# A change to a kernel

A Trainium2 kernel in raw Bass. Each change is traced through the code before it is run; then its result is given, and at the end why.

## The inputs

From the reference program:

~~~python
kernel_name = 'mk_decoder_preln_d1_seqx_r8_83f4bb'
~~~

The reference program's inputs, by name, type and shape:

~~~text
x: float32 [64, 64, 128]
ctx_768: float32 [64, 64, 96]
L0_attn_key: float32 [4, 256, 128]
L0_attn_value: float32 [4, 256, 128]
L0_attn_in_proj_weight: float32 [384, 128]
L0_attn_out_proj_weight: float32 [128, 128]
L0_xattn_Wq: float32 [128, 128]
L0_xattn_bq: float32 [128]
L0_xattn_Wk: float32 [96, 128]
L0_xattn_bk: float32 [128]
L0_xattn_Wv: float32 [96, 128]
L0_xattn_bv: float32 [128]
L0_xattn_W1: float32 [128, 256]
L0_xattn_b1: float32 [256]
L0_xattn_W2: float32 [256, 128]
L0_xattn_b2: float32 [128]
L0_ffn_wq: float32 [128, 128]
L0_ffn_wk: float32 [128, 128]
L0_ffn_wv: float32 [128, 128]
L0_ffn_wo: float32 [128, 128]
L0_ffn_w_router: float32 [128, 8]
L0_ffn_wg: float32 [8, 128, 384]
L0_ffn_wu: float32 [8, 128, 384]
L0_ffn_wd: float32 [8, 384, 128]
L0_ffn_g1: float32 [128]
L0_ffn_g2: float32 [128]
~~~

## The kernel

This version passes the check below. Parts that the changes do not touch are left out, as marked.

~~~python
from contextlib import ExitStack
import numpy as np
import concourse.bass as bass
from concourse import mybir
F32 = mybir.dt.float32
BF16 = mybir.dt.bfloat16
I32 = mybir.dt.int32
ALU = mybir.AluOpType
ACT = mybir.ActivationFunctionType
AX = mybir.AxisListType
P = 128
BATCH, SEQ, E, CE = 64, 64, 128, 96
HEADS, D = 16, 8
TOKENS = BATCH * SEQ
TILE, SUB = 512, 4
TILES = TOKENS // TILE
SUBS = TOKENS // P
EXPERTS, HIDDEN = 8, 384
HC = HIDDEN // P
FF = 256
W_GATE, W_UP, W_DOWN = 0, HIDDEN, 2 * HIDDEN
W_ALL = W_DOWN + HC * E
USED = (2 * TOKENS + EXPERTS * (P - 1)) // P
BLOCKS = USED + 1
UNROLL = 8
DUMMIES = USED - 2 * TOKENS // P
REGION = TOKENS // P + 1
ROW = E + 2
HELD = 4
SCALE = float(D) ** -0.5
VW = HEADS * (D + 1)
HALF = HEADS // 2
SLOTS = 4
GROUPS = HEADS // SLOTS
ROWS = P // GROUPS
QUARTER = P // 4
BANKS = 4
C_ID, C_ROT, C_LOW, C_COS, C_SIN, C_MASK, C_IOTA, C_BLK = 0, 128, 256, 384, 448, 512, 576, 584
C_ROW = C_BLK + BLOCKS
C_PAD = C_ROW + 2 * SUBS
C_ALL = C_PAD + EXPERTS + DUMMIES
N_FIRST_LOADS, N_LOADS = 3, 18
MOVED = 2 * SUB * 16
def slot_row(c):
    h, d = divmod(c, D)
    return h // SLOTS * ROWS + d * SLOTS + h % SLOTS
def by_slot(w):
    return w.rearrange("p (g k d) -> p g d k", g=GROUPS, d=D)
def in_slots(w):
    return w.rearrange("p (g d k) -> p g d k", g=GROUPS, d=D)
def constants():
# ... lines 52 to 64 left out
    c[:, C_COS:C_COS + SEQ] = np.tile(np.repeat(np.cos(emb).T, SLOTS, axis=0), (GROUPS, 1))
    c[:, C_SIN:C_SIN + SEQ] = np.tile(np.repeat(np.sin(emb).T, SLOTS, axis=0), (GROUPS, 1))
# ... lines 67 to 75 left out
SELF, CROSS, ROTARY = range(3)
KINDS = 3
JOBS = sorted(((t, k) for t in range(TILES) for k in range(KINDS)), key=lambda x: 3 * x[0] + 10 * x[1])
N_JOBS = len(JOBS)
TILE_OF, KIND_OF = [t for t, _ in JOBS], [k for _, k in JOBS]
JOB_OF = {x: n for n, x in enumerate(JOBS)}
DISTANCE = 4
assert all(JOB_OF[t, k + 1] - JOB_OF[t, k] >= DISTANCE for t in range(TILES) for k in range(KINDS - 1))
STEPS = {
    2: {SELF: (((), ("st",)), ((), ("ap",)), ((), ("xT",)), (("k",), ())),
        CROSS: (((), ("st",)), ((), ("ap", "cT")), ((), ("k",)), ((), ("xT",))),
        ROTARY: (((), ("st",)), ((), ("ap",)), ((), ("xT",)), (("k",), ("kr", "ap3")))},
    1: {SELF: ((("q",), ("v",)), ((), ()), ((), ()), ((), ())),
        CROSS: ((("q",), ("v",)), ((), ()), ((), ()), ((), ())),
        ROTARY: ((("q",), ("qr",)), ((), ("v",)), ((), ()), ((), ()))},
    -1: {SELF: (((), ()), (("oT",), ("wo",)), ((), ()), ((), ())),
         CROSS: (((), ()), (("oT",), ("h0",)), (("h1",), ()), (("ff",), ())),
         ROTARY: (((), ()), (("oT",), ("wo", "st2")), ((), ("ap2",)), ((), ("hT",)))},
    -2: {SELF: (((), ()), ((), ()), ((), ()), ((), ())),
         CROSS: (((), ()), ((), ()), ((), ()), ((), ())),
         ROTARY: (((), ("lg",)), ((), ("rk",)), ((), ("s0",)), ((), ("s1",)))},
    -3: {SELF: (((), ()), ((), ()), ((), ()), ((), ())),
         CROSS: (((), ()), ((), ()), ((), ()), ((), ())),
         ROTARY: (((), ()), ((), ("s2", "s3")), ((), ()), ((), ()))},
}
MOVES = ("s0", "s1", "s2", "s3")
NOT_ON_PE = ("st", "ap", "ap3", "st2", "ap2") + MOVES
def steps_at(n, p, place):
    for away in (-3, -2, -1, 1, 2):
        if 0 <= n + away < N_JOBS:
            for name in STEPS[away][KIND_OF[n + away]][p][place]:
                yield name, n + away
def first_steps():
    for name in ("st", "ap", "xT", "k", "q", "v"):
        yield name, 0
    for name in ("st", "ap", "xT", "k"):
        yield name, 1
def last_steps():
    last = N_JOBS - 1
    yield "lg", last - 1
    yield "s2", last - 2
    yield "s3", last - 2
    yield "oT", last
    yield "wo", last
    yield "rk", last - 1
    yield "st2", last
    yield "ap2", last
    for name in MOVES:
        yield name, last - 1
    for name in ("hT", "lg", "rk") + MOVES:
        yield name, last
def walk(steps, scores, shift, attend, exps):
    for n in range(N_JOBS):
        for p in range(SUB):
            following = (n, p + 1) if p < SUB - 1 else (n + 1, 0)
            if following[0] < N_JOBS:
                scores(*following)
                shift(*following)
            steps(steps_at(n, p, 0))
            if p > 0:
                attend(n, p - 1)
            elif n > 0:
                attend(n - 1, SUB - 1)
            exps(n, p)
            steps(steps_at(n, p, 1))
    attend(N_JOBS - 1, SUB - 1)
    steps(last_steps())
class Use:
    def __init__(self, c):
        self.c, self.bank = c, c % BANKS
    def filled(self):
        return self.c + 1
    def drained(self):
        return self.c // BANKS + 1
def count_uses():
    uses, norms = {}, {}
    def new(key):
        uses[key] = Use(len(uses))
    def steps(items):
        for name, n in items:
            if name in ("st", "st2"):
                norms[name, n] = len(norms) + 1
            if name not in NOT_ON_PE:
                new((name, n))
    def exps(n, p):
        for g in range(2):
            new(("tr", n, p, g))
# ... lines 163 to 165 left out
USES, NORMS = count_uses()
THIRDS = {m: 0 for m in range(-1, len(NORMS) + 1)}
# ... lines 168 to 170 left out
N_USES = len(USES)
def wait(eng, sem, value):
    if value > 0:
        eng.wait_ge(sem, value)
def build(nc, a, out):
    with ExitStack() as ctx:
        _build(nc, ctx, a, out)
def _build(nc, ctx, a, out):
    def sb(name, shape, dt=F32):
        return ctx.enter_context(nc.sbuf_tensor(name, shape, dt))
    def sem(name):
        return ctx.enter_context(nc.semaphore(name))
    const = sb("const", [P, C_ALL])
# ... lines 184 to 217 left out
    h1T = sb("h1T", [P, 2, TILE])
    hT = sb("hT", [P, TILE])
    qT = [sb(f"qT{r}", [P, TILE]) for r in range(2)]
    kS = [sb(f"kS{r}", [P, TILE]) for r in range(2)]
    room = [sb(f"room{r}", [P, HEADS * TILE]) for r in range(2)]
    xs = [room[0][:, HALF * TILE + t * TILE:HALF * TILE + (t + 1) * TILE].rearrange("p (s e) -> p s e", s=SUB)
          for t in range(TILES)]
    rope = room[1][:, HALF * TILE:(HALF + 4) * TILE].rearrange("p (k t) -> p k t", k=4)
    kbd = [room[r][:, 0:SLOTS * TILE].rearrange("p (h t) -> p h t", h=SLOTS) for r in range(2)]
    vbd = [sb(f"vbd{r}", [P, 2 * SUB * VW]) for r in range(2)]
    shifted = [sb(f"shifted{r}", [P, HEADS, SEQ]) for r in range(2)]
    probsT = [sb(f"probsT{r}", [P, HEADS // 2, P]) for r in range(2)]
    rmax = [sb(f"rmax{r}", [P, HEADS]) for r in range(2)]
    rden = [sb(f"rden{r}", [P, HEADS]) for r in range(2)]
    att = [sb(f"att{r}", [P, SUB, E]) for r in range(2)]
    ones = sb("ones", [P, P])
    warm = sb("warm", [P, 1])
    logits = sb("logits", [P, SUB, EXPERTS])
    top = sb("top", [P, 2, SUB])
    first_at = sb("first_at", [P, 2, SUB])
    less, keyed, second = [sb(name, [P, SUB, EXPERTS]) for name in ("less", "keyed", "second")]
    chosen = sb("chosen", [P, 2, SUB, EXPERTS])
    sel = sb("sel", [P, SUB, EXPERTS])
    carried = sb("carried", [P, SUB + 1, EXPERTS])
    at_expert = sb("at_expert", [P, 2, SUB, EXPERTS])
    pos_f = sb("pos_f", [P, 2, SUB])
    pos_i = [sb(f"pos_i{r}", [P, 2, SUB], I32) for r in range(2)]
    gap, w1st, wsum = [sb(name, [P, SUB]) for name in ("gap", "w1st", "wsum")]
    region_at = sb("region_at", [P, EXPERTS])
    last_row = sb("last_row", [P, EXPERTS])
    pad_at = sb("pad_at", [1, EXPERTS], I32)
    counts_i = sb("counts_i", [1, EXPERTS], I32)
    blocks_i = sb("blocks_i", [1, EXPERTS], I32)
    blocks_f = sb("blocks_f", [1, 4, EXPERTS])
    expert_at = sb("expert_at", [1, BLOCKS], I32)
    base_at = sb("base_at", [1, BLOCKS], I32)
    past = sb("past", [1, 2, BLOCKS, EXPERTS])
    past_sum = sb("past_sum", [1, 3, BLOCKS])
    pads = room[0][:, SLOTS * TILE:SLOTS * TILE + (EXPERTS + DUMMIES) * ROW].rearrange("p (k c) -> p k c", c=ROW)
    spare = room[1][:]
    def spare_pair(at, n):
        return [spare[:, at + r * n:at + (r + 1) * n] for r in range(2)]
    xb = [spare[:, r * ROW:(r + 1) * ROW] for r in range(UNROLL)]
    yb_at = UNROLL * ROW
    yb = [spare[:, yb_at + r * P:yb_at + (r + 1) * P] for r in range(UNROLL)]
    xbT_at = yb_at + UNROLL * P
    xbT = spare_pair(xbT_at, P)
    th, hh = [spare_pair(xbT_at + 2 * P + 2 * k * HIDDEN, HIDDEN) for k in range(2)]
# ... lines 266 to 269 left out
    moved_dram = nc.dram_tensor("moved_dram", [(EXPERTS * REGION + DUMMIES) * P, ROW], F32).ap()
    y_dram = nc.dram_tensor("y_dram", [2 * TOKENS + (EXPERTS + DUMMIES) * P, E], F32).ap()
    banks = ctx.enter_context(nc.psum_tensor("ps_s", [P, GROUPS, 512], F32))
    ps_s = banks[:, :, 0:SLOTS * SEQ].rearrange("p g (k s) -> p g k s", k=SLOTS)
    ring = [ctx.enter_context(nc.psum_tensor(f"ring{r}", [P, 512], F32)) for r in range(BANKS)]
# ... lines 275 to 293 left out
    ring_filled = sem("ring_filled")
    ring_drained = [sem(f"ring_drained{r}") for r in range(BANKS)]
# ... lines 296 to 306 left out
    sel_ready = sem("sel_ready")
    gap_ready = sem("gap_ready")
    weight_ready = sem("weight_ready")
    doubled = sem("doubled")
    rows_known = sem("rows_known")
# ... lines 312 to 314 left out
    pads_known = sem("pads_known")
# ... lines 316 to 319 left out
    y_stored = [sem(f"y_stored{r}") for r in range(UNROLL)]
    xbT_filled, xbT_copied = sem("xbT_filled"), sem("xbT_copied")
    gu_filled, tanh_ready, gated, h_ready = sem("gu_filled"), sem("tanh_ready"), sem("gated"), sem("h_ready")
    w_copied = sem("w_copied")
    y_filled, y_copied = sem("y_filled"), sem("y_copied")
    PARTS = 8
    y_loaded = [sem(f"y_loaded{t}") for t in range(PARTS)]
    first_added = sem("first_added")
    summed = sem("summed")
    stored = sem("stored")
    def used(*key):
        return USES[key]
    chain = [0]
    def in_turn(dve, ins):
        chain[0] += 1
        ins.then_inc(dve_chain, 1)
        dve.wait_ge(dve_chain, chain[0])
    def choose_dve(dve, n):
        V, t, u = nc.vector, TILE_OF[n], used("lg", n)
        iota = const[:, C_IOTA:C_IOTA + EXPERTS].unsqueeze(1).broadcast_to([P, SUB, EXPERTS])
        def wide(x):
            return x.unsqueeze(2).broadcast_to([P, SUB, EXPERTS])
        dve.wait_ge(ring_filled, u.filled())
        V.tensor_copy(logits[:], ring[u.bank][:, 0:SUB * EXPERTS].rearrange("p (s e) -> p s e", s=SUB))\
         .then_inc(ring_drained[u.bank], 1)
        dve.wait_ge(ring_drained[u.bank], u.drained())
        for k, src in enumerate((logits, second)):
            in_turn(dve, V.reduce_max(top[:, k, :], src[:], AX.X))
            in_turn(dve, V.tensor_tensor(less[:], src[:], wide(top[:, k, :]), ALU.is_lt))
            in_turn(dve, V.scalar_tensor_tensor(keyed[:], less[:], float(EXPERTS), iota, ALU.mult, ALU.add))
            in_turn(dve, V.tensor_reduce(first_at[:, k, :], keyed[:], AX.X, ALU.min))
            in_turn(dve, V.tensor_tensor(chosen[:, k], iota, wide(first_at[:, k, :]), ALU.is_equal))
            if k == 0:
                in_turn(dve, V.scalar_tensor_tensor(second[:], chosen[:, 0], -1e30, logits[:], ALU.mult, ALU.add))
        wait(dve, weight_ready, t)
        V.tensor_tensor(gap[:], top[:, 1, :], top[:, 0, :], ALU.subtract).then_inc(gap_ready, 1)
        V.tensor_copy(carried[:, 0, :], region_at[:] if t == 0 else carried[:, SUB, :])
        in_turn(dve, V.tensor_tensor(sel[:], chosen[:, 0], chosen[:, 1], ALU.add))
        for s in range(SUB):
            add = V.tensor_tensor(carried[:, s + 1, :], carried[:, s, :], sel[:, s, :], ALU.add)
            if s < SUB - 1:
                in_turn(dve, add)
            else:
                add.then_inc(sel_ready, 1)
    def place_dve(dve, n):
        V, t, u = nc.vector, TILE_OF[n], used("rk", n)
        dve.wait_ge(ring_filled, u.filled())
        rank = ring[u.bank][:, 0:SUB * EXPERTS].rearrange("p (s e) -> p s e", s=SUB)
        if t == TILES - 1:
            in_turn(dve, V.tensor_copy(last_row[:], ring[u.bank][:, SUB * EXPERTS:(SUB + 1) * EXPERTS]))
        V.tensor_tensor(at_expert[:], chosen[:], rank.unsqueeze(1).broadcast_to([P, 2, SUB, EXPERTS]), ALU.mult)\
         .then_inc(ring_drained[u.bank], 1)
        dve.wait_ge(ring_drained[u.bank], u.drained())
        in_turn(dve, V.reduce_sum(pos_f[:], at_expert[:], AX.X))
        r = t % 2
        wait(dve, rows_moved[r], MOVED * (t // 2))
        V.tensor_copy(pos_i[r][:], pos_f[:])
        rows = const[:, C_ROW:C_ROW + 2 * SUBS].rearrange("p (k s) -> p k s", k=2)[:, :, t * SUB:(t + 1) * SUB]
        V.tensor_copy(moved[r][:].bitcast(I32)[:, :, :, E], rows)
        dve.wait_ge(weight_ready, t + 1)
        in_turn(dve, V.tensor_scalar(wsum[:], w1st[:], 2.0, 2.0, ALU.mult, ALU.add))
        in_turn(dve, V.reciprocal(moved[r][:, 0, :, E + 1], wsum[:]))
        V.tensor_tensor(moved[r][:, 1, :, E + 1], w1st[:], moved[r][:, 0, :, E + 1], ALU.mult).then_inc(rows_known, 1)
    def tables_dve(dve):
        V = nc.vector
        V.tensor_copy(pad_at[:], last_row[0:1, :]).then_inc(pads_known, 1)
        in_turn(dve, V.tensor_scalar(counts_i[:], last_row[0:1, :], float(P - 1), None, ALU.add))
        in_turn(dve, V.tensor_scalar(blocks_i[:], counts_i[:], 7, None, ALU.logical_shift_right))
        in_turn(dve, V.tensor_copy(blocks_f[:, 3, :], blocks_i[:]))
        first = const[0:1, C_IOTA:C_IOTA + EXPERTS]
        in_turn(dve, V.scalar_tensor_tensor(blocks_f[:, 3, :], first, -float(REGION), blocks_f[:, 3, :],
                                            ALU.mult, ALU.add))
        a0, b0 = 3, 0
        for k in (1, 2, 4):
            V.tensor_copy(blocks_f[:, b0, 0:k], blocks_f[:, a0, 0:k])
            in_turn(dve, V.tensor_tensor(blocks_f[:, b0, k:], blocks_f[:, a0, k:], blocks_f[:, a0, 0:EXPERTS - k],
                                         ALU.add))
            a0, b0 = b0, 1 - b0
        ends = blocks_f[:, a0, :]
        in_turn(dve, V.tensor_scalar(blocks_f[:, 2, :], blocks_f[:, 3, :], -1.0, float(REGION), ALU.mult, ALU.add))
        block = const[0:1, C_BLK:C_BLK + BLOCKS]
        def wide(x):
            return x.unsqueeze(1).broadcast_to([1, BLOCKS, EXPERTS])
        in_turn(dve, V.tensor_tensor(past[:, 0], block.unsqueeze(2).broadcast_to([1, BLOCKS, EXPERTS]), wide(ends),
                                     ALU.is_ge))
        V.reduce_sum(past_sum[:, 0], past[:, 0], AX.X)
        in_turn(dve, V.tensor_tensor(past[:, 1], past[:, 0], wide(blocks_f[:, 2, :]), ALU.mult))
        in_turn(dve, V.reduce_sum(past_sum[:, 1], past[:, 1], AX.X))
        V.tensor_scalar(expert_at[:], past_sum[:, 0], float(EXPERTS - 1), float(W_ALL), ALU.min, ALU.mult)
        in_turn(dve, V.tensor_tensor(past_sum[:, 2], past_sum[:, 1], block, ALU.add))
        V.tensor_scalar(base_at[:], past_sum[:, 2], float(P), None, ALU.mult).then_inc(experts_known, 1)
    def blocks(step):
        for j in range(USED):
            step(*divmod(j, UNROLL))
    def later(eng, sem_, value):
        if value > 0:
            eng.wait_ge(sem_, value)
    def there(i, c):
        return 0 <= i * UNROLL + c < USED
# ... lines 419 to 422 left out
    def experts_sp(sp):
        sp.wait_ge(pads_known, 1)
        for e in range(EXPERTS):
            at = sp.value_load(pad_at[0:1, e:e + 1], min_val=0, max_val=(EXPERTS * REGION - 1) * P)
            sp.dma_start(moved_dram[bass.ds(at, P), :], pads[:, e, :]).then_inc(pads_stored, 16)
        sp.wait_ge(experts_known, 1)
        for r in range(2):
            sp.wait_ge(rows_moved[r], MOVED * TILES // 2)
        sp.wait_ge(pads_stored, 16 * (EXPERTS + DUMMIES))
        for j in range(USED):
# ... lines 433 to 444 left out
        for t in range(TILES):
            sp.wait_ge(summed, t + 1)
            sp.dma_start(out_t[t], residual[:, t * SUB:(t + 1) * SUB, :]).then_inc(stored, 16)
        sp.wait_ge(stored, 16 * TILES)
    def experts_pool(pool):
        G = nc.gpsimd
        for j in range(USED):
            r = j % UNROLL
            pool.wait_ge(y_copied, j + 1)
            G.indirect_dma_start(out=y_dram, in_=yb[r], in_offset=None,
                                 out_offset=bass.IndirectOffsetOnAxis(ap=xb[r].bitcast(I32)[:, E:E + 1], axis=0))\
             .then_inc(y_stored[r], 16)
    def experts_pe(pe):
# ... lines 458 to 460 left out
        def expert(i, c):
            j = i * UNROLL + c
            at = expert_at[0:1, j:j + 1]
            return pe.value_load(at, min_val=0, max_val=(EXPERTS - 1) * W_ALL)
        def weights(at, column, n):
            span = (EXPERTS - 1) * W_ALL + n
            return w_exp[:].rearrange("p x c -> p (x c)")[:, column:column + span][:, bass.ds(at, n)]
        def rows_T(i, c):
            r = c % UNROLL
            pe.wait_ge(xb_loaded[r], (i + c // UNROLL) * 16 + 16)
            later(pe, xbT_copied, i * UNROLL + c)
            nc.tensor.transpose(x_bank, xb[r][:, 0:E], ident).then_inc(xbT_filled, 1)
        def gate_up(i, c):
            j, r = i * UNROLL + c, c % 2
            pe.wait_ge(xbT_copied, j + 1)
            pe.wait_ge(w_copied, j + 1)
            later(pe, h_ready, j - 1)
            for bank, column in ((g_bank, W_GATE), (u_bank, W_UP)):
                for k in range(HC):
                    w = w_held[c % HELD][:, column + k * P:column + (k + 1) * P]
                    last = mm(bank[r][:, k * P:(k + 1) * P], w, xbT[r], start=True, stop=True)
            last.then_inc(gu_filled, 1)
        def down(i, c, e):
            j, r = i * UNROLL + c, c % 2
            pe.wait_ge(h_ready, j + 1)
            later(pe, y_copied, j - 1)
            for k in range(HC):
                last = mm(y_bank[r], hh[r][:, k * P:(k + 1) * P], weights(e, W_DOWN + k * E, E),
                          start=(k == 0), stop=(k == HC - 1))
            last.then_inc(y_filled, 1)
# ... lines 491 to 495 left out
        def step(i, c):
            e = expert(i, c)
            if there(i, c + 3):
                rows_T(i, c + 3)
            if there(i, c + 2):
                gate_up(i, c + 2)
            down(i, c, e)
        blocks(step)
    def experts_act(act):
        def hold_weights(i, c):
            j = i * UNROLL + c
            at = expert_at[0:1, j:j + 1]
            e = act.value_load(at, min_val=0, max_val=(EXPERTS - 1) * W_ALL)
            span = (EXPERTS - 1) * W_ALL + W_DOWN
            w = w_exp[:].rearrange("p x c -> p (x c)")[:, 0:span][:, bass.ds(e, W_DOWN)]
            later(act, gu_filled, j - HELD + 1)
            nc.scalar.activation(w_held[c % HELD], w, ACT.Copy).then_inc(w_copied, 1)
        def rows_out(i, c):
            j = i * UNROLL + c
            act.wait_ge(xbT_filled, j + 1)
            later(act, gu_filled, j - 1)
            nc.scalar.activation(xbT[c % 2], x_bank, ACT.Copy).then_inc(xbT_copied, 1)
        def tanh(i, c):
            j, r = i * UNROLL + c, c % 2
            act.wait_ge(gu_filled, j + 1)
            later(act, h_ready, j - 1)
            nc.scalar.activation(th[r], g_bank[r], ACT.Tanh, scale=0.5).then_inc(tanh_ready, 1)
        act.wait_ge(experts_known, 1)
        act.wait_ge(gate_up_ready, 1)
        for c in range(3):
            hold_weights(0, c)
# ... lines 527 to 531 left out
        def step(i, c):
            if there(i, c + 3):
                rows_out(i, c + 3)
                hold_weights(i, c + 3)
            if there(i, c + 2):
                tanh(i, c + 2)
        blocks(step)
    def experts_dve(dve):
        V = nc.vector
        def gate(i, c):
            j, r = i * UNROLL + c, c % 2
            dve.wait_ge(tanh_ready, j + 1)
            V.scalar_tensor_tensor(th[r], th[r], 1.0, g_bank[r], ALU.add, ALU.mult).then_inc(gated, 1)
            later(dve, y_filled, j - 1)
            dve.wait_ge(gated, j + 1)
            V.tensor_tensor(hh[r], th[r], u_bank[r], ALU.mult).then_inc(h_ready, 1)
        def copy_y(i, c):
            r = c % UNROLL
            dve.wait_ge(y_filled, i * UNROLL + c + 1)
            later(dve, y_stored[r], (i + c // UNROLL) * 16)
            V.tensor_scalar(yb[r], y_bank[c % 2], xb[r][:, E + 1:E + 2], None, ALU.mult).then_inc(y_copied, 1)
        gate(0, 0)
        gate(0, 1)
        def step(i, c):
            if there(i, c + 2):
                gate(i, c + 2)
            copy_y(i, c)
        blocks(step)
    def combine_dve(dve):
        V = nc.vector
        dve.wait_ge(base_ready, TILES)
        y0, y1 = y_both
        for t in range(TILES):
            sl = slice(t * SUB, (t + 1) * SUB)
            dve.wait_ge(y_loaded[t], 32)
            V.tensor_tensor(y0[:, sl, :], y0[:, sl, :], residual[:, sl, :], ALU.add).then_inc(first_added, 1)
            dve.wait_ge(first_added, t + 1)
            V.tensor_tensor(residual[:, sl, :], y0[:, sl, :], y1[:, sl, :], ALU.add).then_inc(summed, 1)
    block = ctx.enter_context(nc.Block())
    x_t = a["x"].rearrange("b q e -> (b q) e").rearrange("(t s p) e -> t p s e", s=SUB, p=P)
    c_t = a["ctx_768"].rearrange("b q e -> (b q) e").rearrange("(t s p) e -> t p s e", s=SUB, p=P)
    out_t = out.rearrange("b q e -> (b q) e").rearrange("(t s p) e -> t p s e", s=SUB, p=P)
    def column(name, lo=0):
        return a[name][lo:lo + P].rearrange("(p o) -> p o", o=1)
    def nothing(n, p):
        pass
    @block.sync
    def _(sp):
        def load_x(t):
            sp.dma_start(xs[t], x_t[t]).then_inc(x_loaded[t], 16)
        def load_ctx(t):
            if t >= 2:
                sp.wait_ge(ring_filled, used("cT", JOB_OF[t - 2, CROSS]).filled())
            sp.dma_start(cin[t % 2][:], c_t[t]).then_inc(ctx_loaded[t % 2], 16)
        first = [(w_given[:, 0:3, :], a["L0_attn_in_proj_weight"].rearrange("(k p) e -> p k e", p=P)),
# ... lines 587 to 589 left out
        for dst, src in first:
            sp.dma_start(dst, src).then_inc(first_loaded, 16)
        load_x(1)
        loads = [(w_given_f[:, 0, :], a["L0_ffn_wq"]), (w_given_f[:, 1, :], a["L0_ffn_wk"]),
# ... lines 594 to 604 left out
        for dst, src in loads:
            sp.dma_start(dst, src).then_inc(weights_loaded, 16)
        def spread_keys(n):
            r = n % 2
# ... lines 609 to 612 left out
            if KIND_OF[n] == ROTARY:
                sp.wait_ge(k_rotated, TILE_OF[n] + 1)
            else:
                u = used("k", n)
                sp.wait_ge(ring_drained[u.bank], u.drained())
            for k in range(SLOTS):
                sp.dma_start(kbd[r][k:P:SLOTS, k, :], kS[r][k:P:SLOTS, :]).then_inc(kbd_loaded[r], 16)
        def store_dummies():
            sp.wait_ge(pads_ready, 1)
            for k in range(DUMMIES):
                rows = (EXPERTS * REGION + k) * P
                sp.dma_start(moved_dram[rows:rows + P, :], pads[:, EXPERTS + k, :]).then_inc(pads_stored, 16)
        def load_experts():
            sp.dma_start(w_exp[:, :, W_GATE:W_UP], a["L0_ffn_wg"].rearrange("x p h -> p x h"))\
              .then_inc(experts_loaded, 16)
            sp.dma_start(w_exp[:, :, W_UP:W_DOWN], a["L0_ffn_wu"].rearrange("x p h -> p x h"))\
              .then_inc(experts_loaded, 16)
            for k in range(HC):
                sp.dma_start(w_exp[:, :, W_DOWN + k * E:W_DOWN + (k + 1) * E],
                             a["L0_ffn_wd"][:, k * P:(k + 1) * P, :].rearrange("x p e -> p x e"))\
                  .then_inc(experts_loaded, 16)
# ... lines 634 to 651 left out
    def _(pe):
        mm = nc.tensor.matmul
        setup = banks[:, 2, :].rearrange("p (k c) -> p k c", c=P)
        def setup_first():
            pe.wait_ge(first_loaded, 16 * N_FIRST_LOADS)
            for k in range(4):
                last = nc.tensor.transpose(setup[:, k, :], w_given[:, k, :], ident)
            last.then_inc(setup_filled, 1)
            pe.wait_ge(setup_drained, 1)
        def setup_rotated():
# ... lines 662 to 672 left out
            pe.wait_ge(setup_drained, 3)
        def transposes(ps_g, src, rows=P):
            for s in range(SUB):
                last = nc.tensor.transpose(ps_g[0:rows, s * P:(s + 1) * P], src[:, s, :], ident)
            return last
        def values(ps_g, src, w):
            halves = w.rearrange("p (k q d) -> p q k d", q=2, d=D)
            for b in range(2 * SUB):
                for q in range(2):
                    o = ps_g[SEQ * q:SEQ * q + SEQ, b * SEQ:(b + 1) * SEQ].rearrange("p (k d) -> p k d", d=D)
                    last = mm(o, src[:, b * SEQ:(b + 1) * SEQ], halves[:, q], start=True, stop=True)
            return last
        def drained(u):
            pe.wait_ge(ring_drained[u.bank], u.drained())
        def free(u):
            wait(pe, ring_drained[u.bank], u.drained() - 1)
        def use(name, n):
            if name in NOT_ON_PE:
# ... lines 691 to 694 left out
            if name == "xT":
                pe.wait_ge(normed, NORMS["st", n])
            elif name == "hT":
                pe.wait_ge(normed, NORMS["st2", n])
            elif name == "cT":
                pe.wait_ge(ctx_loaded[t % 2], 16 * (t // 2 + 1))
# ... lines 701 to 709 left out
            elif name == "rk":
                pe.wait_ge(sel_ready, t + 1)
                pe.wait_ge(pool_const, 2)
            else:
# ... lines 714 to 749 left out
            else:
# ... lines 751 to 753 left out
                last = mm(ps_g[:], w, (cT if kind == CROSS and name == "k" else xT)[:], start=True, stop=True)
            last.then_inc(ring_filled, 1)
        def scores(n, p):
            pair, r = n * SUB + p, n % 2
            causal = KIND_OF[n] != CROSS
            wait(pe, centered, pair)
            if causal:
                for j in range(GROUPS // 2):
# ... lines 762 to 766 left out
            if p == 0:
                pe.wait_ge(kbd_loaded[r], 16 * SLOTS * (n // 2 + 1))
                if KIND_OF[n] == ROTARY:
                    pe.wait_ge(q_rotated, TILE_OF[n] + 1)
                else:
                    drained(used("q", n))
# ... lines 773 to 779 left out
        def transpose_scores(n, p):
            pe.wait_ge(centered, n * SUB + p + 1)
            flat = shifted[p % 2][:].rearrange("p h k -> p (h k)")
            for g in range(2):
                u = used("tr", n, p, g)
                free(u)
                for k in range(4):
                    c = (4 * g + k) * P
                    last = nc.tensor.transpose(ring[u.bank][:, k * P:(k + 1) * P], flat[:, c:c + P], ident)
                last.then_inc(ring_filled, 1)
        def attend(n, p):
            r, u = n % 2, used("att", n, p)
# ... lines 792 to 796 left out
            for k in range(HEADS // 2):
                c = 2 * (D + 1) * k
                for quarter in range(4):
                    rows = slice(QUARTER * quarter, QUARTER * quarter + QUARTER)
                    at = (2 * p + quarter // 2) * VW + c
                    last = mm(ring[u.bank][rows, c:c + 2 * (D + 1)], probsT[p % 2][:, k, rows],
                              vbd[r][:, at:at + 2 * (D + 1)], start=True, stop=True)
            last.then_inc(ring_filled, 1)
        def steps(items):
            for name, n in items:
                use(name, n)
# ... lines 808 to 813 left out
        for r in range(BANKS):
            pe.wait_ge(ring_drained[r], (N_USES - r + BANKS - 1) // BANKS)
        experts_pe(pe)
    @block.scalar
    def _(act):
        def exps(n, p):
            pair = n * SUB + p
            if pair >= 2:
                act.wait_ge(ring_filled, used("att", *divmod(pair - 2, SUB)).filled())
            for g in range(2):
                u = used("tr", n, p, g)
                act.wait_ge(ring_filled, u.filled())
                nc.scalar.activation(probsT[p % 2][:, 4 * g:4 * g + 4, :],
                                     ring[u.bank][:].rearrange("p (k c) -> p k c", c=P), ACT.Exp, scale=SCALE)\
                  .then_inc(ring_drained[u.bank], 1)
        def apply(n):
            m, t, kind = NORMS["st", n], TILE_OF[n], KIND_OF[n]
            act.wait_ge(factors_ready, m)
            r = m % 2
            for s in range(SUB):
                bias = shift[r][:, 1 if kind == ROTARY else 0, s:s + 1]
                scale = (rboth if kind == ROTARY else rstd)[r][:, s:s + 1]
                last = nc.scalar.activation(xh[:, s, :], xs[t][:, s, :], ACT.Identity, bias=bias, scale=scale)
            last.then_inc(normed, 1)
        def apply_third(n):
            m, t = NORMS["st", n], TILE_OF[n]
            r = m % 2
            for s in range(SUB):
                last = nc.scalar.activation(fres[t % 4][:, s, :], xs[t][:, s, :], ACT.Identity,
                                            bias=shift[r][:, 0, s:s + 1], scale=rstd[r][:, s:s + 1])
            last.then_inc(third_rows, 1)
        def apply_rms(n):
            m, t = NORMS["st2", n], TILE_OF[n]
            act.wait_ge(factors_ready, m)
            wait(act, rows_moved[t % 2], MOVED * (t // 2))
            for s in range(SUB):
                last = nc.scalar.activation(hn[t % 2][:, s, :], hres[:, s, :], ACT.Copy, scale=rstd[m % 2][:, s:s + 1])
            last.then_inc(normed, 1)
        def values_out(u, n):
            act.wait_ge(ring_filled, u.filled())
            v = vbd[n % 2][:].rearrange("p (k c) -> p k c", c=2 * (D + 1))
            ps = ring[u.bank][:].rearrange("p (k c) -> p k c", c=D)
            for q in range(2):
                rows = slice(SEQ * q, SEQ * q + SEQ)
                last = nc.scalar.activation(v[rows, :, q * (D + 1):q * (D + 1) + D], ps[rows], ACT.Copy)
            last.then_inc(ring_drained[u.bank], 1)
        def use(name, n):
            kind, r = KIND_OF[n], n % 2
            if name == "ap":
                apply(n)
            elif name == "ap2":
                apply_rms(n)
            elif name == "ap3":
                apply_third(n)
            elif name == "rk":
                act.wait_ge(gap_ready, TILE_OF[n] + 1)
                nc.scalar.activation(w1st[:], gap[:], ACT.Exp).then_inc(weight_ready, 1)
            if name in MOVES or name in ("st", "ap", "ap3", "st2", "ap2", "wo", "ff", "lg", "rk", "qr", "kr") or (kind == ROTARY and name in ("q", "k")):
                return
            u = used(name, n)
            if name == "v":
                values_out(u, n)
                return
            if name == "k":
                wait(act, kbd_loaded[r], 16 * SLOTS * (n // 2))
            act.wait_ge(ring_filled, u.filled())
            ps_g = ring[u.bank]
            if name == "xT":
                ins = nc.scalar.activation(xT[:], ps_g[:], ACT.Copy)
            elif name == "cT":
                ins = nc.scalar.activation(cT[:], ps_g[0:CE, :], ACT.Copy)
            elif name == "oT" and kind == CROSS:
                ins = nc.scalar.activation(oT[:], ps_g[:], ACT.Identity, bias=cols[:, 2:3])
            elif name == "oT":
                ins = nc.scalar.activation(oT[:], ps_g[:], ACT.Copy)
            elif name == "hT":
# ... lines 890 to 896 left out
            elif name == "k":
                ins = (nc.scalar.activation(kS[r][:], ps_g[:], ACT.Identity, bias=bias_qk[:, 1:2]) if kind == CROSS
                       else nc.scalar.activation(kS[r][:], ps_g[:], ACT.Copy))
            ins.then_inc(ring_drained[u.bank], 1)
        def steps(items):
            for name, n in items:
                use(name, n)
        act.wait_ge(small_ready, 1)
        nc.scalar.activation(warm[:], small[:, 0:1], ACT.Exp)
        act.wait_ge(x_loaded[0], 16)
        first = first_steps()
        for name, n in first:
            use(name, n)
            if name == "ap":
                break
        act.wait_ge(setup_filled, 1)
        given = banks[:, 2, :].rearrange("p (k c) -> p k c", c=P)
        for k in range(2):
            nc.scalar.activation(in_slots(w_a[:, k, :]), by_slot(given[:, k, :]), ACT.Copy)
        nc.scalar.activation(w_a[:, 2:4, :], given[:, 2:4, :], ACT.Copy).then_inc(setup_drained, 1)
        act.wait_ge(pool_const, 1)
        steps(first)
        act.wait_ge(weights_loaded, 16 * N_LOADS)
        turned = banks[:, 2, 0:2 * P].rearrange("p (k c) -> p k c", c=P)
        act.wait_ge(setup_filled, 2)
        nc.scalar.activation(bias_qk[:], banks[:, 2, 2 * P:2 * P + 2], ACT.Copy)
        nc.scalar.activation(w_turned[:], turned, ACT.Copy).then_inc(setup_drained, 1)
        act.wait_ge(setup_filled, 3)
        nc.scalar.activation(w_f[:, 3:5, :], turned, ACT.Copy).then_inc(setup_drained, 1)
        walk(steps, nothing, nothing, nothing, exps)
        act.wait_ge(experts_loaded, 16 * (2 + HC))
        nc.scalar.activation(w_exp[:, :, 0:W_DOWN], w_exp[:, :, 0:W_DOWN], ACT.Copy, scale=cols[:, 6:7])\
          .then_inc(gate_up_ready, 1)
        experts_act(act)
    @block.vector
    def _(dve):
        V = nc.vector
        def shift_scores(n, p):
            pair = n * SUB + p
            dve.wait_ge(scores_ready, pair + 1)
            V.reduce_max(rmax[p % 2][:].rearrange("p (g k) -> p g k", g=GROUPS), ps_s, AX.X).then_inc(rmax_ready, 1)
            if pair >= 2:
                dve.wait_ge(ring_filled, used("tr", *divmod(pair - 2, SUB), 1).filled())
            dve.wait_ge(rmax_ready, pair + 1)
            V.tensor_tensor(shifted[p % 2][:].rearrange("p (g k) s -> p g k s", g=GROUPS), ps_s,
                            rmax[p % 2][:].rearrange("p (g k) -> p g k", g=GROUPS).unsqueeze(3)
                            .broadcast_to([P, GROUPS, SLOTS, SEQ]), ALU.subtract)\
             .then_inc(centered, 1)
        def normalise(n, p):
            r, u = n % 2, used("att", n, p)
            dve.wait_ge(ring_filled, u.filled())
            o = ring[u.bank][:, 0:VW].rearrange("p (h c) -> p h c", h=HEADS)
            V.reciprocal(rden[p % 2][:], o[:, :, D]).then_inc(rden_ready, 1)
            dve.wait_ge(rden_ready, n * SUB + p + 1)
            V.tensor_tensor(att[r][:, p, :].rearrange("p (h d) -> p h d", h=HEADS), o[:, :, 0:D],
                            rden[p % 2][:].unsqueeze(2).broadcast_to([P, HEADS, D]), ALU.mult)\
             .then_inc(ring_drained[u.bank], 1)
        def stats_of(m, src):
            wait(dve, mv_ready, m - 1)
            for s in range(SUB):
                last = V.bn_stats(stats[:, s, :], src[:, s, :])
            last.then_inc(stats_ready, 1)
            wait(dve, factors_ready, m - 2)
            dve.wait_ge(stats_ready, m)
            for s in range(SUB):
                last = V.bn_aggr(mv[m % 2][:, s, :], stats[:, s, :])
            last.then_inc(mv_ready, 1)
        def table(c):
            return const[:, c:c + SEQ].unsqueeze(1).broadcast_to([P, 2 * SUB, SEQ])
        def by_seq(ap):
            return ap.rearrange("p (b q) -> p b q", q=SEQ)
        def use(name, n):
            kind, t = KIND_OF[n], TILE_OF[n]
            if name == "st":
                if kind == SELF:
                    dve.wait_ge(x_loaded[t], 16)
                else:
                    u = used("wo" if kind == CROSS else "ff", JOB_OF[t, kind - 1])
                    dve.wait_ge(ring_drained[u.bank], u.drained())
                stats_of(NORMS["st", n], xs[t])
            elif name == "st2":
                u = used("wo", n)
                dve.wait_ge(ring_drained[u.bank], u.drained())
                stats_of(NORMS["st2", n], hres)
            elif name == "lg":
                choose_dve(dve, n)
            elif name == "rk":
                place_dve(dve, n)
            elif name in ("wo", "ff", "qr", "kr") or (kind == ROTARY and name in ("q", "k")):
                u = used(name, n)
                if name == "ff":
                    dve.wait_ge(b2_added, t + 1)
                elif name == "wo" and kind == ROTARY:
                    wait(dve, base_ready, t)
                    dve.wait_ge(third_rows, t + 1)
                elif name in ("q", "qr"):
                    wait(dve, q_rotated, t)
                elif name in ("k", "kr"):
                    wait(dve, k_rotated, t)
                dve.wait_ge(ring_filled, u.filled())
                ps_g = ring[u.bank]
                drained = ring_drained[u.bank]
                by_sub = ps_g[:].rearrange("p (s e) -> p s e", s=SUB)
                if name == "ff" or name == "wo" and kind == SELF:
                    V.tensor_tensor(xs[t], by_sub, xs[t], ALU.add).then_inc(drained, 1)
                elif name == "wo":
                    V.tensor_tensor(hres[:], by_sub, fres[t % 4][:], ALU.add).then_inc(drained, 1)
                else:
                    k = ("q", "qr", "k", "kr").index(name)
                    V.tensor_tensor(by_seq(rope[:, k, :]), by_seq(ps_g[:]), table(C_SIN if k % 2 else C_COS), ALU.mult)\
                     .then_inc(drained, 1)
        def steps(items):
            for name, n in items:
                use(name, n)
# ... lines 1011 to 1018 left out
        V.tensor_copy(identb[:], ident)
        V.tensor_copy(maskb[:], const[:, C_MASK:C_MASK + SEQ]).then_inc(casts_ready, 1)
        V.tensor_scalar(region_at[:], const[:, C_IOTA:C_IOTA + EXPERTS], float(REGION), None, ALU.mult)
        steps(first)
# ... lines 1023 to 1028 left out
        V.tensor_scalar(w_f[:, 2, :], w_f[:, 2, :], cols[:, 5:6], None, ALU.mult)
        V.tensor_scalar(w_r[:], w_r[:], cols[:, 6:7], None, ALU.mult).then_inc(const_ready, 1)
        shift_scores(0, 0)
        dve.wait_ge(pads_zero, 1)
        V.tensor_copy(pads.bitcast(I32)[:, :, E], const[:, C_PAD:C_PAD + EXPERTS + DUMMIES]).then_inc(pads_ready, 1)
        walk(steps, nothing, shift_scores, normalise, nothing)
        tables_dve(dve)
# ... lines 1036 to 1038 left out
    def _(pool):
        G = nc.gpsimd
# ... lines 1041 to 1046 left out
        count = [0]
        def step(out_, x, y, op, last=None):
            wait(pool, pool_step, count[0])
            ins = G.tensor_tensor(out_, x, y, op)
            ins.then_inc(pool_step, 1)
            count[0] = count[0] + 1
            if last is not None:
                pool.wait_ge(pool_step, count[0])
                pool.sem_inc(last, 1)
        def layer_norm(m, both):
            r = m % 2
            var, mean = mv[r][:, :, 1], mv[r][:, :, 0]
            pool.wait_ge(mv_ready, m)
            wait(pool, normed, m - 2)
            wait(pool, third_rows, THIRDS[m - 2])
            step(pt[:, 0, :], var, eps5, ALU.add)
            step(rstd[r][:], pt[:, 0, :], neg_half, ALU.pow)
# ... lines 1064 to 1073 left out
        def rms(m):
            r = m % 2
            var, mean = mv[r][:, :, 1], mv[r][:, :, 0]
            pool.wait_ge(mv_ready, m)
            wait(pool, normed, m - 2)
            wait(pool, third_rows, THIRDS[m - 2])
            step(pt[:, 0, :], mean, mean, ALU.mult)
            step(pt[:, 1, :], pt[:, 0, :], var, ALU.add)
            step(pt[:, 2, :], pt[:, 1, :], eps6, ALU.add)
            step(rstd[r][:], pt[:, 2, :], neg_half, ALU.pow, factors_ready)
        def use(name, n):
# ... lines 1085 to 1089 left out
            elif name == "ap" and kind == CROSS:
                pool.wait_ge(normed, NORMS["st", n])
                G.tensor_tensor(xs[t], xs[t], b2[:].unsqueeze(1).broadcast_to([P, SUB, E]),
                                ALU.add).then_inc(b2_added, 1)
            elif name == "ap2":
                G.tensor_tensor(xs[t], hres[:], xs[t], ALU.add).then_inc(base_ready, 1)
                pool.wait_ge(normed, NORMS["st2", n])
                wait(pool, rows_moved[t % 2], MOVED * (t // 2))
                G.tensor_copy(moved[t % 2][:, 1, :, 0:E], hn[t % 2]).then_inc(doubled, 1)
            elif name in MOVES:
                s = MOVES.index(name)
                pool.wait_ge(rows_known, t + 1)
                pool.wait_ge(doubled, t + 1)
                for k in range(2):
# ... lines 1104 to 1106 left out
            elif name in ("qr", "kr"):
                u = used(name, n)
                pool.wait_ge(ring_drained[u.bank], u.drained())
                if name == "kr":
                    wait(pool, kbd_loaded[r], 16 * SLOTS * (n // 2))
                    G.tensor_tensor(kS[r][:], rope[:, 2, :], rope[:, 3, :], ALU.add).then_inc(k_rotated, 1)
                else:
                    G.tensor_tensor(qT[r][:], rope[:, 0, :], rope[:, 1, :], ALU.add).then_inc(q_rotated, 1)
        def steps(items):
            for name, n in items:
                use(name, n)
# ... lines 1118 to 1140 left out
INPUTS = ["x", "ctx_768", "L0_attn_in_proj_weight", "L0_attn_out_proj_weight",
# ... lines 1142 to 1145 left out
def kernel(**inputs):
# ... lines 1147 to 1153 left out
    args = {n[3:]: nc.dram_tensor(n, v.shape, _mybir.dt.from_np(v.dtype), kind="ExternalInput").ap()
            for n, v in arrays.items()}
    out = nc.dram_tensor("out", (BATCH, SEQ, E), F32, kind="ExternalOutput").ap()
# ... lines 1157 to 1160 left out
~~~

## The check

Each version is built for the chip and then run in the instruction-level simulator with its race detector on. The run must end, and the outputs must be finite and agree with the reference within bounds. A version can fail by a data race, a semaphore race, a deadlock, NaN or inf, wrong values, a read of memory that it has not written, or a refusal by the build. The simulator fills memory that was never written with NaN and refuses most reads of bytes that still belong to an earlier tile.

## Change 1, to the kernel above

~~~diff
--- before.py
+++ after.py
@@ -5,6 +5,7 @@
 F32 = mybir.dt.float32
 BF16 = mybir.dt.bfloat16
 I32 = mybir.dt.int32
+U32 = mybir.dt.uint32
 ALU = mybir.AluOpType
 ACT = mybir.ActivationFunctionType
 AX = mybir.AxisListType
@@ -93,13 +94,14 @@
          ROTARY: (((), ()), (("oT",), ("wo", "st2")), ((), ("ap2",)), ((), ("hT",)))},
     -2: {SELF: (((), ()), ((), ()), ((), ()), ((), ())),
          CROSS: (((), ()), ((), ()), ((), ()), ((), ())),
-         ROTARY: (((), ("lg",)), ((), ("rk",)), ((), ("s0",)), ((), ("s1",)))},
+         ROTARY: (((), ("lg",)), (("c0",), ("c1", "c2")), ((), ("rk",)), (("pl",), ("s0",)))},
     -3: {SELF: (((), ()), ((), ()), ((), ()), ((), ())),
          CROSS: (((), ()), ((), ()), ((), ()), ((), ())),
-         ROTARY: (((), ()), ((), ("s2", "s3")), ((), ()), ((), ()))},
+         ROTARY: ((("s1",), ("s2",)), (("s3",), ()), ((), ()), ((), ()))},
 }
 MOVES = ("s0", "s1", "s2", "s3")
-NOT_ON_PE = ("st", "ap", "ap3", "st2", "ap2") + MOVES
+CHOICE = ("c0", "c1", "c2")
+NOT_ON_PE = ("st", "ap", "ap3", "st2", "ap2", "pl") + CHOICE + MOVES
 def steps_at(n, p, place):
     for away in (-3, -2, -1, 1, 2):
         if 0 <= n + away < N_JOBS:
@@ -112,18 +114,20 @@
         yield name, 1
 def last_steps():
     last = N_JOBS - 1
-    yield "lg", last - 1
-    yield "s2", last - 2
-    yield "s3", last - 2
+    for name in MOVES[1:]:
+        yield name, last - 2
     yield "oT", last
     yield "wo", last
-    yield "rk", last - 1
+    yield "lg", last - 1
     yield "st2", last
     yield "ap2", last
-    for name in MOVES:
+    for name in CHOICE + ("rk", "pl"):
         yield name, last - 1
-    for name in ("hT", "lg", "rk") + MOVES:
+    for name in ("hT", "lg") + CHOICE + ("rk", "pl"):
         yield name, last
+    for n in (last - 1, last):
+        for name in MOVES:
+            yield name, n
 def walk(steps, scores, shift, attend, exps):
     for n in range(N_JOBS):
         for p in range(SUB):
@@ -233,9 +237,9 @@
     ones = sb("ones", [P, P])
     warm = sb("warm", [P, 1])
     logits = sb("logits", [P, SUB, EXPERTS])
-    top = sb("top", [P, 2, SUB])
-    first_at = sb("first_at", [P, 2, SUB])
-    less, keyed, second = [sb(name, [P, SUB, EXPERTS]) for name in ("less", "keyed", "second")]
+    top = sb("top", [P, SUB, EXPERTS])
+    found = sb("found", [P, SUB, EXPERTS], U32)
+    found_f = sb("found_f", [P, 2, SUB])
     chosen = sb("chosen", [P, 2, SUB, EXPERTS])
     sel = sb("sel", [P, SUB, EXPERTS])
     carried = sb("carried", [P, SUB + 1, EXPERTS])
@@ -244,7 +248,7 @@
     pos_i = [sb(f"pos_i{r}", [P, 2, SUB], I32) for r in range(2)]
     gap, w1st, wsum = [sb(name, [P, SUB]) for name in ("gap", "w1st", "wsum")]
     region_at = sb("region_at", [P, EXPERTS])
-    last_row = sb("last_row", [P, EXPERTS])
+    rank = sb("rank", [P, SUB + 1, EXPERTS])
     pad_at = sb("pad_at", [1, EXPERTS], I32)
     counts_i = sb("counts_i", [1, EXPERTS], I32)
     blocks_i = sb("blocks_i", [1, EXPERTS], I32)
@@ -335,24 +339,24 @@
         ins.then_inc(dve_chain, 1)
         dve.wait_ge(dve_chain, chain[0])
     def choose_dve(dve, n):
-        V, t, u = nc.vector, TILE_OF[n], used("lg", n)
-        iota = const[:, C_IOTA:C_IOTA + EXPERTS].unsqueeze(1).broadcast_to([P, SUB, EXPERTS])
-        def wide(x):
-            return x.unsqueeze(2).broadcast_to([P, SUB, EXPERTS])
-        dve.wait_ge(ring_filled, u.filled())
-        V.tensor_copy(logits[:], ring[u.bank][:, 0:SUB * EXPERTS].rearrange("p (s e) -> p s e", s=SUB))\
-         .then_inc(ring_drained[u.bank], 1)
+        V, u = nc.vector, used("lg", n)
         dve.wait_ge(ring_drained[u.bank], u.drained())
-        for k, src in enumerate((logits, second)):
-            in_turn(dve, V.reduce_max(top[:, k, :], src[:], AX.X))
-            in_turn(dve, V.tensor_tensor(less[:], src[:], wide(top[:, k, :]), ALU.is_lt))
-            in_turn(dve, V.scalar_tensor_tensor(keyed[:], less[:], float(EXPERTS), iota, ALU.mult, ALU.add))
-            in_turn(dve, V.tensor_reduce(first_at[:, k, :], keyed[:], AX.X, ALU.min))
-            in_turn(dve, V.tensor_tensor(chosen[:, k], iota, wide(first_at[:, k, :]), ALU.is_equal))
-            if k == 0:
-                in_turn(dve, V.scalar_tensor_tensor(second[:], chosen[:, 0], -1e30, logits[:], ALU.mult, ALU.add))
+        for s in range(SUB):
+            last = V.max(out=top[:, s, :], in_=logits[:, s, :])
+        in_turn(dve, last)
+        for s in range(SUB):
+            last = V.max_index(out=found[:, s, :], in_max=top[:, s, :], in_values=logits[:, s, :])
+        in_turn(dve, last)
+    def hot_dve(dve, n):
+        V, t = nc.vector, TILE_OF[n]
+        in_turn(dve, V.tensor_copy(found_f[:], found[:, :, 0:2].rearrange("p s k -> p k s")))
         wait(dve, weight_ready, t)
-        V.tensor_tensor(gap[:], top[:, 1, :], top[:, 0, :], ALU.subtract).then_inc(gap_ready, 1)
+        V.tensor_tensor(gap[:], top[:, :, 1], top[:, :, 0], ALU.subtract).then_inc(gap_ready, 1)
+        iota = const[:, C_IOTA:C_IOTA + EXPERTS].unsqueeze(1).unsqueeze(1).broadcast_to([P, 2, SUB, EXPERTS])
+        in_turn(dve, V.tensor_tensor(chosen[:], iota, found_f[:].unsqueeze(3).broadcast_to([P, 2, SUB, EXPERTS]),
+                                     ALU.is_equal))
+    def carry_dve(dve, n):
+        V, t = nc.vector, TILE_OF[n]
         V.tensor_copy(carried[:, 0, :], region_at[:] if t == 0 else carried[:, SUB, :])
         in_turn(dve, V.tensor_tensor(sel[:], chosen[:, 0], chosen[:, 1], ALU.add))
         for s in range(SUB):
@@ -363,13 +367,9 @@
                 add.then_inc(sel_ready, 1)
     def place_dve(dve, n):
         V, t, u = nc.vector, TILE_OF[n], used("rk", n)
-        dve.wait_ge(ring_filled, u.filled())
-        rank = ring[u.bank][:, 0:SUB * EXPERTS].rearrange("p (s e) -> p s e", s=SUB)
-        if t == TILES - 1:
-            in_turn(dve, V.tensor_copy(last_row[:], ring[u.bank][:, SUB * EXPERTS:(SUB + 1) * EXPERTS]))
-        V.tensor_tensor(at_expert[:], chosen[:], rank.unsqueeze(1).broadcast_to([P, 2, SUB, EXPERTS]), ALU.mult)\
-         .then_inc(ring_drained[u.bank], 1)
         dve.wait_ge(ring_drained[u.bank], u.drained())
+        in_turn(dve, V.tensor_tensor(at_expert[:], chosen[:], rank[:, 0:SUB, :].unsqueeze(1)
+                                     .broadcast_to([P, 2, SUB, EXPERTS]), ALU.mult))
         in_turn(dve, V.reduce_sum(pos_f[:], at_expert[:], AX.X))
         r = t % 2
         wait(dve, rows_moved[r], MOVED * (t // 2))
@@ -382,8 +382,8 @@
         V.tensor_tensor(moved[r][:, 1, :, E + 1], w1st[:], moved[r][:, 0, :, E + 1], ALU.mult).then_inc(rows_known, 1)
     def tables_dve(dve):
         V = nc.vector
-        V.tensor_copy(pad_at[:], last_row[0:1, :]).then_inc(pads_known, 1)
-        in_turn(dve, V.tensor_scalar(counts_i[:], last_row[0:1, :], float(P - 1), None, ALU.add))
+        V.tensor_copy(pad_at[:], rank[0:1, SUB, :]).then_inc(pads_known, 1)
+        in_turn(dve, V.tensor_scalar(counts_i[:], rank[0:1, SUB, :], float(P - 1), None, ALU.add))
         in_turn(dve, V.tensor_scalar(blocks_i[:], counts_i[:], 7, None, ALU.logical_shift_right))
         in_turn(dve, V.tensor_copy(blocks_f[:, 3, :], blocks_i[:]))
         first = const[0:1, C_IOTA:C_IOTA + EXPERTS]
@@ -865,10 +865,22 @@
                 apply_rms(n)
             elif name == "ap3":
                 apply_third(n)
-            elif name == "rk":
-                act.wait_ge(gap_ready, TILE_OF[n] + 1)
-                nc.scalar.activation(w1st[:], gap[:], ACT.Exp).then_inc(weight_ready, 1)
-            if name in MOVES or name in ("st", "ap", "ap3", "st2", "ap2", "wo", "ff", "lg", "rk", "qr", "kr") or (kind == ROTARY and name in ("q", "k")):
+            elif name in ("lg", "rk"):
+                u, t = used(name, n), TILE_OF[n]
+                ps = ring[u.bank][:].rearrange("p (s e) -> p s e", e=EXPERTS)
+                if name == "lg":
+                    wait(act, sel_ready, t)
+                    act.wait_ge(ring_filled, u.filled())
+                    nc.scalar.activation(logits[:], ps[:, 0:SUB, :], ACT.Copy).then_inc(ring_drained[u.bank], 1)
+                else:
+                    wait(act, rows_known, t)
+                    act.wait_ge(ring_filled, u.filled())
+                    rows = SUB + 1 if t == TILES - 1 else SUB
+                    nc.scalar.activation(rank[:, 0:rows, :], ps[:, 0:rows, :], ACT.Copy)\
+                      .then_inc(ring_drained[u.bank], 1)
+                    act.wait_ge(gap_ready, t + 1)
+                    nc.scalar.activation(w1st[:], gap[:], ACT.Exp).then_inc(weight_ready, 1)
+            if name in MOVES or name in CHOICE or name in ("pl","st", "ap", "ap3", "st2", "ap2", "wo", "ff", "lg", "rk", "qr", "kr") or (kind == ROTARY and name in ("q", "k")):
                 return
             u = used(name, n)
             if name == "v":
@@ -978,9 +990,13 @@
                 u = used("wo", n)
                 dve.wait_ge(ring_drained[u.bank], u.drained())
                 stats_of(NORMS["st2", n], hres)
-            elif name == "lg":
+            elif name == "c0":
                 choose_dve(dve, n)
-            elif name == "rk":
+            elif name == "c1":
+                hot_dve(dve, n)
+            elif name == "c2":
+                carry_dve(dve, n)
+            elif name == "pl":
                 place_dve(dve, n)
             elif name in ("wo", "ff", "qr", "kr") or (kind == ROTARY and name in ("q", "k")):
                 u = used(name, n)
~~~

### Trace

1. The diff, hunk by hunk.
 - `U32` is added as a dtype name.
 - `STEPS`: ROTARY at -2 becomes lg p0/1, c0 p1/0, c1 and c2 p1/1, rk p2/1, pl p3/0, s0 p3/1. At -3 it is s1 p0/0, s2 p0/1, s3 p1/0. `CHOICE` and "pl" join `NOT_ON_PE`.
 - `last_steps`: reordered.
 - Buffers: `top` becomes [P,4,8]; `found` U32 [P,4,8], `found_f` [P,2,4] and `rank` [P,5,8] are new. `first_at`, `less`, `keyed`, `second` and `last_row` go.
 - `choose_dve` is split into choose, hot and carry, using `V.max` and `V.max_index`.
 - `place_dve` and `tables_dve` read `rank` in SBUF.
 - ACT: lg and rk now drain the ring bank into `logits` and `rank`, with waits on `sel_ready` and `rows_known`.
 - DVE dispatch uses c0, c1, c2 and pl.

2. Job numbers. The sort key is 3t+10k. The tail is R2=16 (26), C6=17 (28), R3=18 (29), C7=19 (31), R4=20 (32), R5=21 (35), R6=22 (38), R7=23 (41). So `last` = 23.

3. Is every new step walked exactly once at the tail?
 - R4: lg to s0 at n=22, s1 to s3 at n=23.
 - R5: lg to s0 at n=23. s1 to s3 would fall at n=24, and `for name in MOVES[1:]: yield name, last - 2` supplies them.
 - R6: hT at n=23 p3; lg, the choices, rk, pl and all moves are in `last_steps`.
 - R7: oT to pl and then its moves. Each occurs once, in order.

4. Shapes of the top-two search. `V.max` takes `logits[:, s, :]`, 8 values, and gives 8 sorted values in `top[:, s, :]`. `max_index` gives 8 uint32 indices. All operands are in SBUF at partition 0, so quadrants agree. The Trainium skill names MATCH_VALUE_LOAD + FIND_INDEX_8 as a VectorE pair. `found[:, :, 0:2]` rearranged to p k s is [P,2,4] and is cast to fp32. The equality has `iota` with steps 0,0,1 and `found_f` with steps 4,1,0 over [2,4,8]: three free dims, as `at_expert` already has. Indices 0..7 are exact in fp32. `chosen[:, 0]` marks the largest and `chosen[:, 1]` the second, as before. `gap` is top[...,1] minus top[...,0], the same sign. An exact tie would depend on how equal values are indexed; nothing printed shows ties.

5. Same-engine read-after-write on DVE. The skill says DVE order alone does not make such a read safe. The four `V.max` are followed by `in_turn(dve, last)`, then the four `max_index` and another `in_turn`. The queue is strict FIFO, so the last one's completion covers the earlier three. `found_f` is chained before the comparison, `chosen` before carry, and `sel` before the sums. `carried[:, 0, :]` is copied just before the chained `sel` add, so it has landed by the first sum. Its source `carried[:, SUB, :]` ended the previous carry, and many chained instructions lie between.

6. `logits`: who writes and who overwrites? ACT writes after `ring_filled`; DVE waits `ring_drained[u.bank]` at `u.drained()`, which that activation increments. Overwrite for tile t: `wait(act, sel_ready, t)`. For t=1 that needs tile 0's carry, issued after tile 0's chained `max_index`. For t=0 there is no earlier reader. For t=7 it needs 7 carries, and R6's c2 precedes R7's lg. Closed by the `sel_ready` wait.

7. `rank`: ACT writes rows 0..3 (0..4 at t=7) from ring columns s*8+e, the columns the old code read, with row 4 at columns 32..39. `place_dve` waits for the drain. Tile t is overwritten only after `wait(act, rows_known, t)`, whose increment ends place(t-1). `tables_dve` reads `rank[0:1, SUB, :]` after pl of R7 has waited for that drain. Row 4 is never read before it is written.

8. `w1st` and `gap`. Exp(t) overwrites `w1st`, last read by the instruction that increments `rows_known` to t, and ACT waited for exactly that value. `gap` is rewritten after `wait(dve, weight_ready, t)`. Does this wait stall? rk(t-1) must precede c1(t) in order: R4's rk is at n=22 p2, R5's c1 at n=23 p1; R6's rk precedes R7's c1. It does not.

9. The removed `ring_filled` waits protected `sel` and `carried` against PE's rk read. Could carry(t+1) overwrite them early? DVE's pl(t) waits for the drain of rk(t), ACT drained it only after `ring_filled`, and pl(t) precedes c2(t+1): R4's pl at n=22 p3, R5's c2 at n=23 p1; in the tail, pl of R6 comes before c0 of R7. `chosen` is likewise read in pl(t), chained, before c1(t+1).

10. PSUM banks. lg and rk have one reader now, ACT. PE's later use waits for `u.drained() - 1` in `free`, and each use still has one increment: DVE no longer drains them, and ACT returns after its own branch through the list holding "lg" and "rk". The final PE counts by N_USES still match, because `CHOICE` and "pl" are excluded from uses. Increments of one bank are serialised by reuse, so no foreign increment meets a wait.

11. Deadlock, normal trip n=22 with R4. PE lg fills after hT's earlier drain; ACT lg needs `sel_ready` 4, long met. DVE c0 at p1/0 waits for ACT work at p0/1. PE rk at p2/1 needs `sel_ready` 5 from c2 at p1/1. ACT rk needs `rows_known` 4, from R3's pl. DVE pl at p3/0 follows it, and pool s0 at p3/1 needs `rows_known` 5. All edges point backward in the walk.

12. Deadlock over moves. ap2 of R6 at n=23 p2/1 waits `rows_moved[0]` for tiles 0, 2, 4; R4's s3 is at p1/0 of that job. ap2 of R5 at n=22 p2 needs R3's moves, finished in issue at n=21. ap2 of R7 waits `MOVED * 3` on parity 1, and R5's s1 to s3 open `last_steps`. pl of R7 needs only R5's moves, so postponing R6's moves behind pl of R7 makes no cycle. pl of R6 needs tiles 0, 2, 4. The moves of one parity never overlap two tiles, since pl(t) waits for the full count of t-2.

13. Tail on ACT: oT, lg(R6), ap2(R7), rk(R6). ap2 needs the pool's factors, which need DVE st2, which needs wo(R7), drained by DVE before c0(R6). DVE c0(R6) needs ACT lg(R6), which precedes ap2. DVE does st2 before c0. No loop appears. hT for R7 replaces hT of R6 only after ACT waited for lg(R6)'s fill.

14. Unseen lines: the starts of PE and pool `use`, PE's rk body, and `count_uses`. PE and `count_uses` are seen to test `NOT_ON_PE`; the visible pool branches give no action for the new names. SBUF growth is small, as several removed tensors offset the new ones.

15. Weighing. No fault was found in order, count, shape or tail. The riskiest access is ACT's overwrite of `rank` and `w1st` against DVE's placing of the previous tile; `wait(act, rows_known, t)` closes both. Remaining doubt lies in tie handling of `max_index` and the unseen lines. The forecast is a pass.

Verdict before the run: it passes the check (chance of passing: 84 in 100).

### Result

The version passed the check.

## Why change 1 passed

A near version deadlocked:

~~~text
DeadlockException: Deadlock detected!
simulate(): machine quiescent with 11 timeline(s) still parked — deadlock:
  Core 0: ACT waits for PL, PL waits for ACT.
  Core 0: ACT is stuck at I-12843 (Activation, kernel.py:850): rows_moved1 (Sem150) is 288 and must be >= 384. PL I-17466 (DMACopy, kernel.py:1120) would add 16, but comes 4 instructions after I-17460, where PL is stuck; 13 more instructions would add to it.
  Core 0: PL is stuck at I-17460 (EventSemaphore, just before kernel.py:1114): normed (Sem137) is 31 and must be >= 32. ACT I-12846 (Activation, kernel.py:850) would add 1, but comes 3 instructions after I-12843, where ACT is stuck.
[cut]
~~~

From that version to this one:

~~~diff
--- before.py
+++ after.py
@@ -115,4 +115,6 @@
 def last_steps():
     last = N_JOBS - 1
+    for name in MOVES[1:]:
+        yield name, last - 2
     yield "oT", last
     yield "wo", last
@@ -120,6 +122,4 @@
     yield "st2", last
     yield "ap2", last
-    for name in MOVES[1:]:
-        yield name, last - 2
     for name in CHOICE + ("rk", "pl"):
         yield name, last - 1
~~~

The weak point was the order in `last_steps`. `MOVED` is `2 * SUB * 16` = 128, so "ap2" of the last tile (t = 7) makes ACT run `wait(act, rows_moved[t % 2], MOVED * (t // 2))` with value 384 on `rows_moved1`. Tiles 1 and 3 give 256, and "s0" of tile 5, issued in the walk, gives 32: 288. The missing 96 are the two 16-count DMAs of each of "s1", "s2" and "s3" of tile 5 (job `last - 2`).

In the near version these came after "ap2" of `last`. Pool had to pass `pool.wait_ge(normed, NORMS["st2", n])`, value 32 (24 "st" and 8 "st2"), before issuing them, while ACT had to see them complete before `apply_rms` could raise `normed` to 32. The message shows both halves: ACT at 288 of 384, Pool at 31 of 32.

This version yields `for name in MOVES[1:]: yield name, last - 2` first. Those moves need `rows_known` and `doubled` at 6, which "pl" and "ap2" of tile 5 supply inside the walk. The later placement of tile 6's moves is harmless, since tile 7's waits use the other parity.

The deciding rule comes from the code: an in-order queue must issue the increments another engine waits for before it waits on that engine for work that comes after that engine's wait. The message confirms it.

On a chip. No chip run of this version is shown, and a pass in the simulator leaves that open.

The trace in hindsight. Step 12 decided it: "ap2 of R7 waits `MOVED * 3` on parity 1, and R5's s1 to s3 open `last_steps`" is exactly the order the near version lacked. The job indices in steps 2 and 3 recount correctly.

Step 14 is false in "SBUF growth is small": the changed tensors go from 120 to 112 four-byte words per partition, a shrink of 32 bytes. Step 15 calls the `rank` and `w1st` overwrite riskiest; the near run points to the move order, which step 12 had closed.

Steps 9 and 14 rested on left-out lines (PE's "rk" body, the starts of `use`, `count_uses`). The pass settles the build, and that ties did not spoil this input; tie order in general is not run.

To carry over. When software-pipelined steps are moved to later jobs, recount the epilogue: for each engine's wait there, sum the increments issued before it, and check that the issuing queue does not first wait on the waiting engine for work that comes after that wait.
